# A change to a kernel

A Trainium2 kernel in raw Bass. Each change is traced through the code before it is run; then its result is given, and at the end why.

## The inputs

The reference program's inputs, by name, type and shape:

~~~text
x: float32 [4, 512, 512]
ctx_1024: float32 [4, 512, 256]
L0_attn_w_atten: float32 [1536, 512]
L0_attn_w_proj: float32 [512, 512]
L0_xattn_Wq: float32 [128, 256]
L0_xattn_bq: float32 [128]
L0_xattn_Wk: float32 [128, 256]
L0_xattn_bk: float32 [128]
L0_ffn_W_router: float32 [512, 8]
L0_ffn_We_gate: float32 [8, 512, 352]
L0_ffn_We_up: float32 [8, 512, 352]
L0_ffn_We_down: float32 [8, 352, 512]
L0_ffn_Ws_gate: float32 [512, 704]
L0_ffn_Ws_up: float32 [512, 704]
L0_ffn_Ws_down: float32 [704, 512]
~~~

## The kernel

This version passes the check below. Parts that the changes do not touch are left out, as marked.

~~~python
from contextlib import ExitStack
import numpy as np
import concourse.bass as bass
from concourse import mybir
P = 128
F32 = mybir.dt.float32
F32R = mybir.dt.float32r
I32 = mybir.dt.int32
ALU = mybir.AluOpType
ACT = mybir.ActivationFunctionType
AX_X = mybir.AxisListType.X
BATCHES, TOKENS, DIM = 4, 512, 512
CTX = 256
HEADS, HDIM = 16, 32
EXPERTS, EDIM = 8, 352
SHARED = 2
SLOTS = EXPERTS + SHARED
TT = TOKENS // P
TILES = BATCHES * TT
CC = DIM // P
GROUPS = HEADS * HDIM // P
GH = P // HDIM
STEPS = GROUPS * TT
BT = 256
BA = BT // P
BLOCKS = BATCHES * TOKENS // BT
ROUTED_BLOCKS = 2 * BLOCKS + EXPERTS - 1
SLOT_COLS = (ROUTED_BLOCKS + 1) * BA
GU_SIZE, D_SIZE = SLOTS * 2 * DIM * EDIM, SLOTS * EDIM * DIM
EXP_LAG, DIVIDE_LAG, TURN_LAG, WEIGH_LAG = 1, 2, 3, 4
HCHUNKS = [(f * P, min(P, EDIM - f * P)) for f in range((EDIM + P - 1) // P)]
NF = len(HCHUNKS)
# ... lines 33 to 36 left out
def build(nc, x, ctxT, waT, wpT, wqT, wkT, bq, bk, wr, we, cosT, sinT, out):
    with ExitStack() as stack:
        def sb(name, shape, dt=F32):
            return stack.enter_context(nc.sbuf_tensor(name, shape, dt))
# ... lines 41 to 47 left out
        first_i = sb("first_i", [P, EXPERTS + 1], I32)
        xn3_d = nc.dram_tensor("xn3_d", [BATCHES * TOKENS, DIM], F32).ap()
        token_d = nc.dram_tensor("token_d", [SLOT_COLS * P, 1], I32).ap()
        y_d = nc.dram_tensor("y_d", [(ROUTED_BLOCKS + 1) * BT, DIM], F32).ap()
        attention = stack.enter_context(ExitStack())
        def sb(name, shape, dt=F32):
            return attention.enter_context(nc.sbuf_tensor(name, shape, dt))
# ... lines 55 to 67 stand in the diff
        mx = sb("mx", [P, 2, GH])
        nb = sb("nb", [P, 2, GH])
        sums = sb("sums", [P, 2, GH])
        rsum = sb("rsum", [P, 2, GH])
        ctx_sb = sb("ctx_sb", [P, CTX // P, TOKENS])
        wp_sb = sb("wp_sb", [P, CC, DIM])
# ... lines 74 to 94 left out
        r_sc = sb("r_sc", [P, TT, EXPERTS])
        r_t = sb("r_t", [P, TT, EXPERTS])
        r_m = sb("r_m", [P, TT])
        r_oh = sb("r_oh", [P, TT, EXPERTS])
        attention.close()
        def sb(name, shape, dt=F32):
# ... lines 101 to 110 stand in the diff
        h_lo = sb("h_lo", [P, NF, BT], F32R)
        y_sb = sb("y_sb", [P, BA, DIM])
        class Path:
            def __init__(self, name):
                self.x = sb(name + "_x", [P, BA, DIM])
                self.xT_hi = sb(name + "_xT_hi", [P, CC, BT], F32R)
                self.xT_lo = sb(name + "_xT_lo", [P, CC, BT], F32R)
                self.x_loaded = sem(name + "_x_loaded")
                self.x_turned = sem(name + "_x_turned")
                self.xT_hi_done = sem(name + "_xT_hi_done")
                self.xT_done = sem(name + "_xT_done")
                self.gu_mm = sem(name + "_gu_mm")
                self.sg_done = sem(name + "_sg_done")
                self.h_done = sem(name + "_h_done")
                self.h_hi_done = sem(name + "_h_hi_done")
                self.hT_done = sem(name + "_hT_done")
                self.y_mm = sem(name + "_y_mm")
                self.y_out = sem(name + "_y_out")
        shared = Path("shared")
        picked = sb("picked", [P, 2, 2, DIM])
        pick_i = sb("pick_i", [P, 2, 2], I32)
        tri = sb("tri", [P, P])
        ones = sb("ones", [P, P])
# ... lines 134 to 139 left out
        tots = sb("tots", [P, TILES, EXPERTS])
        before = sb("before", [P, TILES + 1, EXPERTS])
        steps = sb("steps", [P, EXPERTS, BLOCKS - 1])
# ... lines 143 to 145 left out
        first_row = sb("first_row", [P, EXPERTS])
        row = sb("row", [P, TILES, EXPERTS])
        row_k = sb("row_k", [P, 2, TILES])
        place_lo = sb("place_lo", [P, 2, TILES], I32)
        place_hi = sb("place_hi", [P, 2, TILES], I32)
        place_i = sb("place_i", [P, 2, TILES], I32)
        routed = Path("routed")
# ... lines 153 to 158 stand in the diff
        E_MAX, E_EXP, E_DIVIDE, E_TURN, E_COPY = 1, 2, 3, 4, 5
        MIXES = {18: (0,), 19: (1,), 20: (2,), 21: (3,)}
        LN3_TURNS = {24: (0, 1), 26: (2, 3)}
# ... lines 162 to 171 stand in the diff
            group, at = divmod(place, 2 * TT)
            return ((group + 1, QK_PLACES[at]),) if at in QK_PLACES and group + 1 < GROUPS else ()
        x_loaded = sem("x_loaded")
# ... lines 175 to 192 left out
        stacked = sem("stacked")
# ... lines 194 to 203 left out
        proj_mm = sem("proj_mm")
        proj_added = sem("proj_added")
# ... lines 206 to 220 left out
        r_shift = sem("r_shift")
        r_exp = sem("r_exp")
        raw_loaded = sem("raw_loaded")
        hi_made = sem("hi_made")
        lo_made = sem("lo_made")
# ... lines 226 to 228 left out
        count_mm = sem("count_mm")
        d_link = sem("d_link")
# ... lines 231 to 246 left out
        STACK = 2 * 3 * GH * 16
        ROUTER_LINKS = 19
        def weight_chunks(gu, d):
            return ([gu[:, i:i + 2, :] for i in range(0, 2 * CC, 2)] +
                    [d[:, 0:NF - 1, :], d[0:HCHUNKS[-1][1], NF - 1, :]])
        WC = CC + 2
        RAW = 3 * 16
# ... lines 254 to 264 left out
        def _(sp):
            sp.dma_start(acc[:, 0:TT, :], x_v[0]).then_inc(x_loaded, 16)
            def load_context(p):
                sp.wait_ge(aT_done, p * TT)
                sp.dma_start(ctx_sb[:], ctx_v[:, bass.ds(p * NCTX, NCTX), :]).then_inc(ctx_loaded, 16)
            def stack_heads(b, g):
                for i, (stacks, parts) in enumerate(((qs, (rope_b, rope_b, rope_a)), (ks, (rope_b, rope_a, rope_b)))):
                    sp.wait_ge(rope_done, b * (2 * GROUPS) + (2 * g + i + 1))
                    for j, part in enumerate(parts):
                        for h in range(GH):
                            sp.dma_start(stacks[j * HDIM:(j + 1) * HDIM, g % 2, h, :].bitcast(F32),
                                         part[i][h * HDIM:(h + 1) * HDIM, :]).then_inc(stacked, 16)
            def store_xn3(p, ln):
                sp.wait_ge(ln_xn, ln * TT + TT)
                sp.dma_start(xn3_v[:, bass.ds(p * TT, TT), :], xn[:]).then_inc(xn3_stored, 16)
# ... lines 280 to 286 left out
                                 (acc[:, TT:TILES, :], x[TT * P:, :].rearrange("(t p) d -> p t d", p=P))])]
            for loaded, moves in loads:
                if loaded is w_loaded:
# ... lines 290 to 300 stand in the diff
                    stack_heads(b + 1, 0)
            beside(0, None)
            with sp.Fori(1, BATCHES - 1) as b:
                beside(b, b - 1)
# ... lines 305 to 331 stand in the diff
            def store_blocks(e):
                lo, hi = block_range(sp, e)
                with sp.Fori(lo, hi) as j:
                    sp.wait_ge(routed.y_out, j * BA + (BA + 2))
                    sp.dma_start(y_d[bass.ds(j * BT, BT), :].rearrange("(a p) d -> p a d", p=P), y_sb[:])\
                        .then_inc(y_stored, 16)
            with sp.Fori(0, EXPERTS - 1) as e:
# ... lines 339 to 342 left out
            with sp.Fori(total, ROUTED_BLOCKS + 1) as j:
                sp.dma_start(y_d[bass.ds(j * BT, BT), :].rearrange("(a p) d -> p a d", p=P),
                             zero_row[:].unsqueeze(1).to_broadcast([P, BA, DIM])).then_inc(y_stored, 16)
            with sp.Fori(0, BLOCKS) as j:
                sp.wait_ge(shared.x_turned, j * BA + (BLOCKS + 1) * BA)
                load_tokens((j + 1) % BLOCKS)
                sp.wait_ge(tile_done, j + 1)
                sp.dma_start(out_v[:, bass.ds(j * BA, BA), :], acc[:, bass.ds(j * BA, BA), :]).then_inc(stored, 16)
            sp.wait_ge(stored, 16 * BLOCKS)
        @block.gpsimd
        def _(pool):
# ... lines 354 to 376 left out
            pool.wait_ge(r_link, BATCHES * ROUTER_LINKS)
            pool.wait_ge(xn3_stored, 16 * BATCHES + 1)
            nc.gpsimd.memset(table_zero[:], 0).then_inc(consts_b, 1)
            nc.gpsimd.memset(tri[:], 1.0).then_inc(zeroed, 1)
# ... lines 381 to 416 left out
            with pool.Fori(0, BLOCKS) as j:
# ... lines 418 to 420 left out
                nc.gpsimd.tensor_copy(pick_i[:], slot_i[:, :, bass.ds(j * BA, BA)]).then_inc(pick_copied, 1)
# ... lines 422 to 429 left out
        def _(act):
            def copy_turned(dst, ln, tiles):
                for t in tiles:
                    act.wait_ge(ln_tr, ln * TT + t + 1)
                    nc.scalar.copy(dst[:, :, t * P:(t + 1) * P],
                                   ps[:, X_BANK + t % 2, :].rearrange("p (c n) -> p c n", c=CC)).then_inc(ln_xnT, 1)
# ... lines 436 to 442 left out
            def copy_probsT(b, n, h):
# ... lines 444 to 447 left out
                nc.scalar.copy(probsT[n % 2][:, h, 0:w], ps[:, T_BANK + h % 2, 0:w]).then_inc(pT_done, 1)
            def copy_yT(b, n):
                if n % TT == TT - 1:
                    act.wait_ge(pv_mm, b * STEPS + n + 1)
                    nc.scalar.copy(yT[:, n // TT, :], ps[:, O_BANK, :]).then_inc(yT_done, 1)
            def cross(p, ln, place):
                if place == CTX_QK + 1:
                    for i, dst in enumerate((q2, k2)):
                        act.wait_ge(qk2_mm, p * 2 + i + 1)
                        nc.scalar.activation(dst[:], ps[:, X_BANK + i, :], ACT.Identity, bias=bias_sb[:, i:i + 1],
                                             scale=1.0).then_inc(qk2_done, 1)
                copy_turned(xn_xT, ln, LN2_TURNS.get(place - 1, ()))
                for t in ENERGIES.get(place - E_EXP, ()):
                    act.wait_ge(e_nb, p * TT + t + 1)
                    nc.scalar.activation(att[:, t % 2, :], ps[:, X_BANK + t % 2, :], ACT.Exp, bias=a_nb[:, t:t + 1],
                                         scale=1.0, accum_out=a_sums[:, t:t + 1]).then_inc(e_exp, 1)
                for t in ENERGIES.get(place - E_COPY, ()):
                    act.wait_ge(aT_mm, p * TT + t + 1)
                    nc.scalar.copy(attT[:, :, t * P:(t + 1) * P],
                                   ps[:, X_BANK + t % 2, :].rearrange("p (c n) -> p c n", c=TT)).then_inc(aT_done, 1)
                copy_turned(xn_xT, ln + 1, LN3_TURNS.get(place - 1, ()))
# ... lines 469 to 474 stand in the diff
                    nc.scalar.copy(v_sb[:, t, :], ps[:, X_BANK + t % 2, :]).then_inc(v_done, 1)
                for r in range(STEPS + WEIGH_LAG):
                    for h in range(GH):
# ... lines 478 to 481 left out
                        for place in places(r, h):
                            if p is not None:
                                cross(p, b * 3 - 1, place)
# ... lines 485 to 490 stand in the diff
            attend(0, None)
            act.wait_ge(w_loaded, 16 * W_LOADS)
# ... lines 493 to 533 stand in the diff
            with act.Fori(0, EXPERTS // 2) as pair:
                for k in range(2):
                    split(pair * 2 + (k + 2), k)
                    lo, hi = block_range(act, pair * 2 + k)
                    with act.Fori(lo, hi) as j:
                        silu(routed, j)
# ... lines 540 to 542 left out
        def _(pe):
            pe.wait_ge(consts, 3)
            def turn_ln(ln, tiles, free):
                for t in tiles:
# ... lines 547 to 551 left out
                    for c in range(CC):
                        last = nc.tensor.transpose(ps[:, X_BANK + t % 2, c * P:(c + 1) * P], xn[:, t, c * P:(c + 1) * P],
                                                   ident[:])
                    last.then_inc(ln_tr, 1)
            def project_qk(b, g, i):
                e = 2 * g + i
                if not isinstance(b, int) or b or e:
                    pe.wait_ge(qk_used, b * (2 * GROUPS) + e)
                for c in range(CC):
                    col = i * DIM + g * P
                    last = nc.tensor.matmul(ps[:, QK_BANK, :], wa_sb[:, c, col:col + P], xnT[:, c, :],
                                            start=(c == 0), stop=(c == CC - 1))
                last.then_inc(qk_mm, 1)
            def scores(b, n, h):
                g, i = divmod(n, TT)
                w = max((i + 1) * P, 2 * P)
                if h == 0:
                    pe.wait_ge(stacked, b * (GROUPS * STACK) + (g + 1) * STACK)
# ... lines 570 to 574 left out
            def turn_probs(b, n, h):
# ... lines 576 to 578 left out
                for j in range(n % TT + 1):
                    last = nc.tensor.transpose(ps[:, T_BANK + h % 2, j * P:(j + 1) * P],
                                               probs[n % TT][:, h, j * P:(j + 1) * P], ident[:])
                last.then_inc(pT_mm, 1)
            def weigh(b, n, j):
# ... lines 584 to 588 left out
                for h in range(GH):
                    last = nc.tensor.matmul(ps[h * HDIM:(h + 1) * HDIM, O_BANK, i * P:(i + 1) * P],
# ... lines 591 to 595 left out
            def project_out(p, free):
# ... lines 597 to 599 left out
                for t in range(TT):
                    if t >= 2:
                        pe.wait_ge(proj_added, p * TT + t - 1)
                    for c in range(CC):
                        last = nc.tensor.matmul(ps[:, X_BANK + t % 2, :], yT[:, c, t * P:(t + 1) * P], wp_sb[:, c, :],
                                                start=(c == 0), stop=(c == CC - 1))
                    last.then_inc(proj_mm, 1)
            def cross(p, ln, place, free=None):
                if place == CTX_QK:
                    pe.wait_ge(ctx_loaded, p * 16 + 16)
                    pe.wait_ge(free[0], free[1])
                    for i, w in enumerate((wq_sb, wk_sb)):
                        for c in range(NCTX):
                            last = nc.tensor.matmul(ps[:, X_BANK + i, :], w[:, c, :], ctx_sb[:, c, :],
# ... lines 614 to 623 left out
                for t in ENERGIES.get(place - E_TURN, ()):
                    pe.wait_ge(a_ready, p * TT + t + 1)
                    for c in range(TT):
                        last = nc.tensor.transpose(ps[:, X_BANK + t % 2, c * P:(c + 1) * P],
                                                   att[:, t % 2, c * P:(c + 1) * P], ident[:])
                    last.then_inc(aT_mm, 1)
                for t in MIXES.get(place, ()):
# ... lines 631 to 634 left out
                    for c in range(TT):
                        last = nc.tensor.matmul(ps[:, X_BANK + t % 2, :], xn_xT[:, c, t * P:(t + 1) * P], attT[:, c, :],
# ... lines 637 to 639 left out
                if place == ROUTE:
                    pe.wait_ge(ln_xnT, (ln + 1) * TT + TT)
                    for t in range(TT):
                        for c in range(CC):
                            last = nc.tensor.matmul(ps[:, X_BANK, t * EXPERTS:(t + 1) * EXPERTS],
                                                    xn_xT[:, c, t * P:(t + 1) * P], wr_sb[:, c, :],
                                                    start=(c == 0), stop=(c == CC - 1))
                    last.then_inc(r_mm, 1)
            def attend(b, p, last=False):
# ... lines 649 to 652 left out
                for t in range(TT):
                    if t >= 2:
                        pe.wait_ge(v_done, b * TT + t - 1)
                    elif p is not None:
                        pe.wait_ge(proj_added, p * TT + TT - 1 + t)
# ... lines 658 to 690 left out
            attend(0, None)
            pe.wait_ge(w_loaded, 16 * W_LOADS)
            with pe.Fori(1, BATCHES - 1) as b:
# ... lines 694 to 739 stand in the diff
            pe.wait_ge(shared.y_out, (BLOCKS + 1) * BA)
            pe.wait_ge(slots_ready, 1)
            with pe.Fori(0, EXPERTS // 2) as pair:
                for k in range(2):
                    pe.wait_ge(lo_made, pair * (2 * WC) + WC * (k + 2))
# ... lines 745 to 749 left out
            pe.wait_ge(routed.xT_done, total * BA + BA)
            pe.wait_ge(routed.y_out, total * BA + BA)
            pass_wait(pe)
            pe.wait_ge(lo_made, SLOTS * WC)
# ... lines 754 to 756 left out
        def _(dve):
# ... lines 758 to 760 left out
            def normalise(b, ln, stored):
                pass_wait(dve)
                for t in range(TT):
                    nc.vector.bn_stats(stats[:, t, :], acc[:, bass.ds(b * TT + t, 1), :]
                                       .rearrange("p o d -> p (o d)")).then_inc(ln_stats, 1)
                per = 2 * TT
                dve.wait_ge(ln_stats, ln * per + TT)
                pass_wait(dve)
                for t in range(TT):
                    nc.vector.bn_aggr(mv[:, t, :], stats[:, t, :]).then_inc(ln_stats, 1)
                dve.wait_ge(ln_stats, ln * per + per)
                nc.vector.tensor_scalar(veps[:], mv[:, :, 1], EPS, None, ALU.add).then_inc(ln_var, 1)
                if not isinstance(ln, int) or ln:
                    dve.wait_ge(ln_tr, ln * TT)
                if stored is not None:
                    dve.wait_ge(xn3_stored, stored)
                dve.wait_ge(ln_rstd, ln + 1)
                for t in range(TT):
                    nc.vector.tensor_scalar(xn[:, t, :], acc[:, bass.ds(b * TT + t, 1), :]
                                            .rearrange("p o d -> p (o d)"), mv[:, t, 0:1], rstd[:, t:t + 1],
                                            ALU.subtract, ALU.mult).then_inc(ln_xn, 1)
            swap = [i ^ 1 for i in range(32)]
            ROPE_LINKS = 5
            def rope(b, g, i):
                e = 2 * g + i
                if not isinstance(b, int) or b or g:
                    dve.wait_ge(stacked, b * (GROUPS * STACK) + g * STACK)
                links = b * (2 * GROUPS * ROPE_LINKS) + e * ROPE_LINKS
                raw, low, high = ps[:, QK_BANK, :], rope_a[i], rope_b[i]
# ... lines 790 to 823 left out
            def add_to_residual(b, tiles, ready, added):
                for t in tiles:
                    dve.wait_ge(ready, b * TT + t + 1)
                    tile = acc[:, bass.ds(b * TT + t, 1), :].rearrange("p o d -> p (o d)")
                    nc.vector.tensor_tensor(tile, tile, ps[:, X_BANK + t % 2, :], ALU.add).then_inc(added, 1)
                if TT - 1 in tiles:
                    dve.wait_ge(added, b * TT + TT)
            def route(b):
                count = [0]
                def link(ins):
                    count[0] += 1
                    ins.then_inc(r_link, 1)
                    dve.wait_ge(r_link, b * ROUTER_LINKS + count[0])
# ... lines 837 to 841 left out
                nc.vector.tensor_tensor(r_t[:], logits, wide(r_m[:]), ALU.subtract).then_inc(r_shift, 1)
# ... lines 843 to 861 left out
            def cross(p, ln, place):
                for t in ENERGIES.get(place - E_MAX, ()):
                    dve.wait_ge(e_mm, p * TT + t + 1)
                    nc.vector.tensor_reduce(a_mx[:, t:t + 1], ps[:, X_BANK + t % 2, :], AX_X, ALU.max)\
                        .then_inc(e_max, 1)
                    dve.wait_ge(e_max, p * TT + t + 1)
                    nc.vector.tensor_scalar(a_nb[:, t:t + 1], a_mx[:, t:t + 1], -1.0, None, ALU.mult)\
                        .then_inc(e_nb, 1)
                for t in ENERGIES.get(place - E_DIVIDE, ()):
                    dve.wait_ge(e_exp, p * TT + t + 1)
                    nc.vector.reciprocal(a_rsum[:, t:t + 1], a_sums[:, t:t + 1]).then_inc(e_rsum, 1)
                    dve.wait_ge(e_rsum, p * TT + t + 1)
                    nc.vector.tensor_scalar(att[:, t % 2, :], att[:, t % 2, :], a_rsum[:, t:t + 1], None,
                                            ALU.mult).then_inc(a_ready, 1)
                mixed = MIXES.get(place - 1, ())
                add_to_residual(p, mixed, xm_mm, xm_added)
                if TT - 1 in mixed:
# ... lines 879 to 884 stand in the diff
                    normalise(p, b * 3 - 1, None)
                for r in range(STEPS + WEIGH_LAG):
                    for h in range(GH):
# ... lines 888 to 891 left out
                        for place in places(r, h):
                            for g, i in later_group(place - 1):
                                rope(b, g, i)
                            if p is not None:
                                cross(p, b * 3 - 1, place)
                            if place == NEXT_NORM and not last:
                                if p is None:
                                    dve.wait_ge(w_loaded, 16 * W_LOADS)
# ... lines 900 to 905 stand in the diff
                rope(0, 0, i)
            attend(0, None)
# ... lines 908 to 946 stand in the diff
                link(nc.vector.tensor_scalar(nblk[:], nblk[:], 1.0, None, ALU.add))
                for e in range(EXPERTS):
                    link(nc.vector.tensor_tensor(first[:, e + 1:e + 2], first[:, e:e + 1], nblk[:, e:e + 1], ALU.add))
                link(nc.vector.tensor_copy(first_i[:], first[:]))
                link(nc.vector.tensor_scalar(first_row[:], first[:, 0:EXPERTS], float(BT), None, ALU.mult))
                link(nc.vector.tensor_tensor(row[:], within, before[:, 0:TILES, :], ALU.add))
                link(nc.vector.tensor_tensor(row[:], row[:], first_row[:].unsqueeze(1)
                                             .to_broadcast([P, TILES, EXPERTS]), ALU.add))
                for k in range(2):
                    link(nc.vector.tensor_tensor(both[:], onehot[:, k], row[:], ALU.mult))
                    link(nc.vector.tensor_reduce(row_k[:, k, :], both[:], AX_X, ALU.add))
                link(nc.vector.tensor_copy(slot_i[:], row_k[:]))
                link(nc.vector.tensor_scalar(place_lo[:], slot_i[:], P - 1, None, ALU.bitwise_and))
                link(nc.vector.tensor_scalar(place_hi[:], slot_i[:], P.bit_length() - 1, None,
                                             ALU.arith_shift_right))
                nc.vector.scalar_tensor_tensor(out=place_i[:], in0=place_lo[:], scalar=float(SLOT_COLS),
                                               in1=place_hi[:], op0=ALU.mult, op1=ALU.add).then_inc(slots_ready, 1)
            def turn(path, block):
# ... lines 965 to 1000 stand in the diff
                for k in range(2):
                    for i in range(WC):
                        low_part(pair * 2 + (k + 2), k, i)
                    lo, hi = block_range(dve, pair * 2 + k)
                    with dve.Fori(lo, hi) as j:
# ... lines 1006 to 1019 stand in the diff
                    for a in range(BA):
                        if k == 0:
                            dve.wait_ge(pick_loaded[a], j * 32 + 32)
                        tile = tile_of(j, a)
                        nc.vector.scalar_tensor_tensor(
                            out=tile, in0=picked[:, a, k, :], scalar=weight[:, k, bass.ds(j * BA + a, 1)], in1=tile,
                            op0=ALU.mult, op1=ALU.add).then_inc(acc_link, 1)
                    dve.wait_ge(acc_link, j * (2 * BA) + (k + 1) * BA)
# ... lines 1028 to 1066 left out
~~~

## The check

Each version is built for the chip and then run in the instruction-level simulator with its race detector on. The run must end, and the outputs must be finite and agree with the reference within bounds. A version can fail by a data race, a semaphore race, a deadlock, NaN or inf, wrong values, a read of memory that it has not written, or a refusal by the build. The simulator fills memory that was never written with NaN and refuses most reads of bytes that still belong to an earlier tile. The race detector takes semaphore waits and drains, with what follows from them, as order. Queue order serves between TensorE's matmuls and transposes, except in the row-tile case below; on another engine it does not order a compute instruction's write after an earlier compute instruction's read, whatever the distance. It also counts as data races, when nothing orders them, two engines on one PSUM bank and 32-partition quadrant, reads included; two matmuls from different row tiles of one tiling mode into one bank and quadrant; and two Pool instructions in which different Q7 cores both read or both write the same 16 partitions, the cores being counted from each operand's start partition. A wait on an engine's compute instruction covers its earlier compute instructions. Most reads of SBUF or PSUM bytes last written under another tensor's name are refused, padding included.

## Change 1, to the kernel above

~~~diff
--- before.py
+++ after.py
@@ -55,13 +55,15 @@
         wa_sb = sb("wa_sb", [P, CC, 3 * DIM])
         cos_sb = sb("cos_sb", [P, TOKENS])
         sin_sb = sb("sin_sb", [P, TOKENS])
+        xnT = sb("xnT", [P, CC, TOKENS])
+        rope_a = [sb(f"rope_a{i}", [P, TOKENS]) for i in range(2)]
+        rope_b = [sb(f"rope_b{i}", [P, TOKENS]) for i in range(2)]
+        room = 3 * (2 * CC * EDIM + NF * DIM) - (CC * 3 * DIM + 2 * TOKENS + CC * TOKENS + 4 * TOKENS)
+        sb("spare", [P, room])
         mask = sb("mask", [P, TOKENS])
-        xnT = sb("xnT", [P, CC, TOKENS])
         v_sb = sb("v_sb", [P, TT, DIM])
         qs = sb("qs", [3 * HDIM, 2, GH, TOKENS], F32R)
         ks = sb("ks", [3 * HDIM, 2, GH, TOKENS], F32R)
-        rope_a = [sb(f"rope_a{i}", [P, TOKENS]) for i in range(2)]
-        rope_b = [sb(f"rope_b{i}", [P, TOKENS]) for i in range(2)]
         assert WEIGH_LAG == TT
         probs = [sb(f"probs{i}", [P, GH, (i + 1) * P]) for i in range(TT)]
         probsT = [sb(f"probsT{i}", [P, GH, (TT - 1 + i) * P]) for i in range(2)]
@@ -101,10 +103,12 @@
             return stack.enter_context(nc.sbuf_tensor(name, shape, dt))
         gu_raw = sb("gu_raw", [P, 2 * CC, EDIM])
         d_raw = sb("d_raw", [P, NF, DIM])
-        gu_hi = [sb(f"gu_hi{k}", [P, 2 * CC, EDIM], F32R) for k in range(2)]
-        gu_lo = [sb(f"gu_lo{k}", [P, 2 * CC, EDIM], F32R) for k in range(2)]
-        d_hi = [sb(f"d_hi{k}", [P, NF, DIM], F32R) for k in range(2)]
-        d_lo = [sb(f"d_lo{k}", [P, NF, DIM], F32R) for k in range(2)]
+        gu_hi, d_hi, gu_lo, d_lo = [], [], [], []
+        for k in range(2):
+            gu_hi.append(sb(f"gu_hi{k}", [P, 2 * CC, EDIM], F32R))
+            d_hi.append(sb(f"d_hi{k}", [P, NF, DIM], F32R))
+            gu_lo.append(sb(f"gu_lo{k}", [P, 2 * CC, EDIM], F32R))
+            d_lo.append(sb(f"d_lo{k}", [P, NF, DIM], F32R))
         sg = sb("sg", [P, NF, BT])
         hf = sb("hf", [P, NF, BT])
         h_hi = sb("h_hi", [P, NF, BT], F32R)
@@ -153,6 +157,7 @@
         shared.loads, routed.loads = 1, BA
         ps = stack.enter_context(nc.psum_tensor("ps", [P, 8, 512], F32))
         S_BANK, T_BANK, O_BANK, QK_BANK, X_BANK = 0, 2, 4, 5, 6
+        XT_BANK, Y_BANK, COUNT_BANK = 3, 5, 7
         CTX_QK = 0
         LN2_TURNS = {2: (0, 1), 4: (2, 3)}
         ENERGIES = {6: (0, 1), 12: (2, 3)}
@@ -162,10 +167,21 @@
         ROUTE = 28
         CROSS_PLACES = ROUTE + 2
         NEXT_NORM = 27
-        SPLIT_PLACES = (7, 10, 13, 15, 17, 19)
         NEXT_TURNS = {31: (0, 1), 33: (2, 3)}
         NEXT_QK = {35: 0, 37: 1}
+        SPLIT_PLACES = (28, 30, 32, 34, 36, 38)
+        EARLY_BLOCKS, EARLY_PERIOD = 4, 7
+        EARLY_GU = {1: 0, 2: 1, 3: 2}
+        EARLY_TURN = 4
+        EARLY_Y = {7: 0, 9: 1}
+        EARLY_PLACES = (EARLY_BLOCKS - 1) * EARLY_PERIOD + 11
         QK_PLACES = {0: 0, 2: 1}
+        def early(place, steps):
+            for j in range(EARLY_BLOCKS):
+                if place - j * EARLY_PERIOD in steps:
+                    yield j, steps[place - j * EARLY_PERIOD]
+        def later(steps, by):
+            return {place + by: value for place, value in steps.items()}
         def places(step, head):
             return (2 * step + head // 2,) if head % 2 == 1 else ()
         def later_group(place):
@@ -290,11 +306,23 @@
                     stack_heads(0, 0)
                 for dst, src in moves:
                     sp.dma_start(dst, src).then_inc(loaded, 16)
+            gu_v = we[0:GU_SIZE].rearrange("(r p n) -> p r n", p=P, n=EDIM)
+            d_v = we[GU_SIZE:GU_SIZE + D_SIZE].rearrange("(r n) -> r n", n=DIM)
+            def load_weights(s):
+                if not isinstance(s, int) or s:
+                    sp.wait_ge(lo_made, s * WC)
+                f0, fn = HCHUNKS[-1]
+                sp.dma_start(gu_raw[:], gu_v[:, bass.ds(s * (2 * CC), 2 * CC), :]).then_inc(raw_loaded, 16)
+                sp.dma_start(d_raw[:, 0:NF - 1, :], d_v[bass.ds(s * EDIM, (NF - 1) * P), :]
+                             .rearrange("(f p) n -> p f n", p=P)).then_inc(raw_loaded, 16)
+                sp.dma_start(d_raw[0:fn, NF - 1, :], d_v[bass.ds(s * EDIM + f0, fn), :]).then_inc(raw_loaded, 16)
             def beside(b, p, last=False):
                 if p is not None:
                     load_context(p)
                 for g in range(1, GROUPS):
                     stack_heads(b, g)
+                if last:
+                    load_weights(0)
                 if p is not None:
                     store_xn3(p, b * 3)
                 if not last:
@@ -305,27 +333,19 @@
             beside(BATCHES - 1, BATCHES - 2, last=True)
             def load_tokens(block):
                 sp.dma_start(shared.x[:], xn3_v[:, bass.ds(block * BA, BA), :]).then_inc(shared.x_loaded, 16)
-            gu_v = we[0:GU_SIZE].rearrange("(r p n) -> p r n", p=P, n=EDIM)
-            d_v = we[GU_SIZE:GU_SIZE + D_SIZE].rearrange("(r n) -> r n", n=DIM)
-            def load_weights(s):
-                if not isinstance(s, int) or s:
-                    sp.wait_ge(lo_made, s * WC)
-                f0, fn = HCHUNKS[-1]
-                sp.dma_start(gu_raw[:], gu_v[:, bass.ds(s * (2 * CC), 2 * CC), :]).then_inc(raw_loaded, 16)
-                sp.dma_start(d_raw[:, 0:NF - 1, :], d_v[bass.ds(s * EDIM, (NF - 1) * P), :]
-                             .rearrange("(f p) n -> p f n", p=P)).then_inc(raw_loaded, 16)
-                sp.dma_start(d_raw[0:fn, NF - 1, :], d_v[bass.ds(s * EDIM + f0, fn), :]).then_inc(raw_loaded, 16)
             load_context(BATCHES - 1)
             sp.wait_ge(yT_done, BATCHES * GROUPS)
-            load_weights(0)
             load_tokens(0)
+            load_weights(1)
+            for j in range(EARLY_BLOCKS):
+                sp.wait_ge(shared.x_turned, j * BA + BA)
+                load_tokens(j + 1)
             store_xn3(BATCHES - 1, BATCHES * 3 - 1)
-            load_weights(1)
             sp.wait_ge(consts_b, 6)
             sp.dma_start(token_d.rearrange("(p n) o -> p (n o)", p=P), table_zero[:]).then_inc(table_cleared, 16)
             sp.wait_ge(xn3_stored, 16 * BATCHES + 1)
             load_weights(2)
-            with sp.Fori(0, BLOCKS) as j:
+            with sp.Fori(EARLY_BLOCKS, BLOCKS) as j:
                 sp.wait_ge(shared.x_turned, j * BA + BA)
                 load_tokens((j + 1) % BLOCKS)
             sp.wait_ge(slots_ready, 1)
@@ -469,6 +489,9 @@
                 if place == ROUTE + 1:
                     act.wait_ge(r_shift, p + 1)
                     nc.scalar.activation(r_sc[:], r_t[:], ACT.Exp).then_inc(r_exp, 1)
+            def high_part(n, buf, i):
+                src, dst = weight_chunks(gu_raw, d_raw)[i], weight_chunks(gu_hi[buf], d_hi[buf])[i]
+                nc.scalar.copy(dst, src).then_inc(hi_made, 1)
             def attend(b, p, last=False):
                 for t in range(TT):
                     act.wait_ge(v_mm, b * TT + t + 1)
@@ -485,6 +508,11 @@
                             if place - 1 in NEXT_TURNS and not last:
                                 act.wait_ge(qk_mm, b * (2 * GROUPS) + 2 * GROUPS)
                                 copy_turned(xnT, b * 3 + 1, NEXT_TURNS[place - 1])
+                            if place in SPLIT_PLACES and last:
+                                if place == SPLIT_PLACES[0]:
+                                    act.wait_ge(raw_loaded, RAW)
+                                    act.wait_ge(stacked, BATCHES * GROUPS * STACK)
+                                high_part(0, 0, SPLIT_PLACES.index(place))
                     if 0 <= r - WEIGH_LAG < STEPS:
                         copy_yT(b, r - WEIGH_LAG)
             copy_turned(xnT, 0, range(TT))
@@ -493,41 +521,46 @@
             with act.Fori(1, BATCHES - 1) as b:
                 attend(b, b - 1)
             attend(BATCHES - 1, BATCHES - 2, last=True)
-            def high_part(n, buf, i):
-                src, dst = weight_chunks(gu_raw, d_raw)[i], weight_chunks(gu_hi[buf], d_hi[buf])[i]
-                nc.scalar.copy(dst, src).then_inc(hi_made, 1)
             def split(n, buf):
                 act.wait_ge(slot_done, n - 1)
                 act.wait_ge(raw_loaded, n * RAW + RAW)
                 for i in range(WC):
                     high_part(n, buf, i)
-            for place in range(CROSS_PLACES):
-                cross(BATCHES - 1, 3 * BATCHES - 2, place)
-                if place in SPLIT_PLACES:
-                    if place == SPLIT_PLACES[0]:
-                        act.wait_ge(raw_loaded, RAW)
-                    high_part(0, 0, SPLIT_PLACES.index(place))
             def turn(path, block):
                 for a in range(BA):
                     act.wait_ge(path.x_turned, block * BA + a + 1)
                     nc.scalar.copy(path.xT_hi[:, :, a * P:(a + 1) * P],
-                                   ps[:, 3 + a, :].rearrange("p (c n) -> p c n", c=CC)).then_inc(path.xT_hi_done, 1)
+                                   ps[:, XT_BANK + a, :].rearrange("p (c n) -> p c n", c=CC)).then_inc(path.xT_hi_done, 1)
+            def silu_chunk(path, j, f):
+                fn = HCHUNKS[f][1]
+                act.wait_ge(path.gu_mm, j * NF + f + 1)
+                nc.scalar.activation(sg[0:fn, f, :], ps[0:fn, f, 0:BT], ACT.Silu).then_inc(path.sg_done, 1)
+            def hidden_high(path, j, f):
+                fn = HCHUNKS[f][1]
+                act.wait_ge(path.h_done, j * NF + NF + f + 1)
+                nc.scalar.copy(h_hi[0:fn, f, :], hf[0:fn, f, :]).then_inc(path.h_hi_done, 1)
             def silu(path, j):
                 for f in range(NF + 1):
                     if f < NF:
-                        fn = HCHUNKS[f][1]
-                        act.wait_ge(path.gu_mm, j * NF + f + 1)
-                        nc.scalar.activation(sg[0:fn, f, :], ps[0:fn, f, 0:BT], ACT.Silu).then_inc(path.sg_done, 1)
+                        silu_chunk(path, j, f)
                     if f >= 1:
-                        fn = HCHUNKS[f - 1][1]
-                        act.wait_ge(path.h_done, j * NF + NF + f)
-                        nc.scalar.copy(h_hi[0:fn, f - 1, :], hf[0:fn, f - 1, :]).then_inc(path.h_hi_done, 1)
+                        hidden_high(path, j, f - 1)
                 turn(path, j + 1)
             turn(shared, 0)
+            for place in range(EARLY_PLACES):
+                cross(BATCHES - 1, 3 * BATCHES - 2, place)
+                for j, f in early(place, later(EARLY_GU, 1)):
+                    silu_chunk(shared, j, f)
+                for j, f in early(place, later(EARLY_GU, 2)):
+                    hidden_high(shared, j, f)
+                for j, _ in early(place, {EARLY_TURN + 1: 0}):
+                    turn(shared, j + 1)
+            for j in range(EARLY_BLOCKS, EARLY_BLOCKS + 2):
+                silu(shared, j)
             act.wait_ge(raw_loaded, 2 * RAW)
             for i in range(WC):
                 high_part(1, 1, i)
-            with act.Fori(0, BLOCKS) as j:
+            with act.Fori(EARLY_BLOCKS + 2, BLOCKS) as j:
                 silu(shared, j)
             turn(routed, 0)
             act.wait_ge(slots_ready, 1)
@@ -694,46 +727,65 @@
                 attend(b, b - 1)
             attend(BATCHES - 1, BATCHES - 2, last=True)
             project_out(BATCHES - 1, [(r_shift, BATCHES - 1), (ln_xnT, (3 * BATCHES - 3) * TT + TT)])
-            for place in range(CROSS_PLACES):
-                cross(BATCHES - 1, 3 * BATCHES - 2, place, (proj_added, BATCHES * TT))
-            pe.wait_ge(r_shift, BATCHES)
             def turn(path, block):
                 pe.wait_ge(path.x_loaded, block * (16 * path.loads) + 16 * path.loads)
                 for a in range(BA):
                     for c in range(CC):
-                        last = nc.tensor.transpose(ps[:, 3 + a, c * P:(c + 1) * P], path.x[:, a, c * P:(c + 1) * P],
+                        last = nc.tensor.transpose(ps[:, XT_BANK + a, c * P:(c + 1) * P], path.x[:, a, c * P:(c + 1) * P],
                                                    ident[:])
                     last.then_inc(path.x_turned, 1)
+            def gate_up(path, j, buf, f):
+                f0, fn = HCHUNKS[f]
+                pe.wait_ge(path.h_done, j * NF + f + 1)
+                for m in range(2):
+                    terms = [(w, xT, m * CC + c, c) for w, xT in ((gu_hi[buf], path.xT_hi), (gu_lo[buf], path.xT_hi),
+                                                                  (gu_hi[buf], path.xT_lo)) for c in range(CC)]
+                    for i, (w, xT, r, c) in enumerate(terms):
+                        last = nc.tensor.matmul(ps[0:fn, f, m * BT:(m + 1) * BT], w[:, r, f0:f0 + fn], xT[:, c, :],
+                                                start=(i == 0), stop=(i == len(terms) - 1))
+                last.then_inc(path.gu_mm, 1)
+            def down(buf, f, a, bank):
+                fn = HCHUNKS[f][1]
+                for i, (h, w) in enumerate(((h_hi, d_hi[buf]), (h_hi, d_lo[buf]), (h_lo, d_hi[buf]))):
+                    last = nc.tensor.matmul(ps[:, bank, :], h[0:fn, f, a * P:(a + 1) * P], w[0:fn, f, :],
+                                            start=(f == 0 and i == 0), stop=(f == NF - 1 and i == 2),
+                                            skip_group_check=True)
+                return last
             def expert(path, j, buf):
                 pe.wait_ge(path.xT_done, j * BA + BA)
-                for f, (f0, fn) in enumerate(HCHUNKS):
-                    pe.wait_ge(path.h_done, j * NF + f + 1)
-                    for m in range(2):
-                        terms = [(w, xT, m * CC + c, c) for w, xT in ((gu_hi[buf], path.xT_hi), (gu_lo[buf], path.xT_hi),
-                                                                      (gu_hi[buf], path.xT_lo)) for c in range(CC)]
-                        for i, (w, xT, r, c) in enumerate(terms):
-                            last = nc.tensor.matmul(ps[0:fn, f, m * BT:(m + 1) * BT], w[:, r, f0:f0 + fn], xT[:, c, :],
-                                                    start=(i == 0), stop=(i == len(terms) - 1))
-                    last.then_inc(path.gu_mm, 1)
+                for f in range(NF):
+                    gate_up(path, j, buf, f)
                 turn(path, j + 1)
                 pe.wait_ge(path.y_out, j * BA + BA)
-                for f, (f0, fn) in enumerate(HCHUNKS):
+                for f in range(NF):
                     pe.wait_ge(path.hT_done, j * NF + f + 1)
                     for a in range(BA):
-                        for i, (h, w) in enumerate(((h_hi, d_hi[buf]), (h_hi, d_lo[buf]), (h_lo, d_hi[buf]))):
-                            last = nc.tensor.matmul(ps[:, 5 + a, :], h[0:fn, f, a * P:(a + 1) * P], w[0:fn, f, :],
-                                                    start=(f == 0 and i == 0), stop=(f == NF - 1 and i == 2),
-                                                    skip_group_check=True)
+                        last = down(buf, f, a, Y_BANK + a)
                         if f == NF - 1:
                             last.then_inc(path.y_mm, 1)
+            turn(shared, 0)
+            for place in range(EARLY_PLACES):
+                cross(BATCHES - 1, 3 * BATCHES - 2, place, (proj_added, BATCHES * TT))
+                for j, f in early(place, EARLY_GU):
+                    if f == 0:
+                        pe.wait_ge(lo_made, WC)
+                        pe.wait_ge(shared.xT_done, j * BA + BA)
+                    gate_up(shared, j, 0, f)
+                for j, _ in early(place, {EARLY_TURN: 0}):
+                    turn(shared, j + 1)
+                for j, a in early(place, EARLY_Y):
+                    pe.wait_ge(shared.hT_done, j * NF + NF)
+                    pe.wait_ge(shared.y_out, j * BA + (BA + a))
+                    for f in range(NF):
+                        last = down(0, f, a, Y_BANK)
+                    last.then_inc(shared.y_mm, 1)
+            pe.wait_ge(r_shift, BATCHES)
             pe.wait_ge(consts_b, 6)
-            turn(shared, 0)
             pe.wait_ge(both_done, 1)
             flat = both[:].rearrange("p t e -> p (t e)")
-            nc.tensor.matmul(ps[:, 7, 0:P], tri[:], flat, start=True, stop=True)
-            nc.tensor.matmul(ps[:, 7, P:2 * P], ones[:], flat, start=True, stop=True).then_inc(count_mm, 1)
-            pe.wait_ge(lo_made, WC)
-            with pe.Fori(0, BLOCKS) as j:
+            nc.tensor.matmul(ps[:, COUNT_BANK, 0:P], tri[:], flat, start=True, stop=True)
+            nc.tensor.matmul(ps[:, COUNT_BANK, P:2 * P], ones[:], flat, start=True, stop=True).then_inc(count_mm, 1)
+            with pe.Fori(EARLY_BLOCKS, BLOCKS) as j:
                 expert(shared, j, 0)
             pe.wait_ge(shared.xT_done, (BLOCKS + 1) * BA)
             turn(routed, 0)
@@ -879,6 +931,11 @@
                     normalise(p, ln + 1, None)
                 if place == ROUTE + 1:
                     route(p)
+            def low_part(n, buf, i):
+                dve.wait_ge(hi_made, n * WC + (i + 1))
+                src, high, dst = (weight_chunks(gu, d)[i] for gu, d in
+                                  ((gu_raw, d_raw), (gu_hi[buf], d_hi[buf]), (gu_lo[buf], d_lo[buf])))
+                nc.vector.tensor_tensor(dst, src, high.bitcast(F32), ALU.subtract).then_inc(lo_made, 1)
             def attend(b, p, last=False):
                 if p is not None:
                     add_to_residual(p, range(TT), proj_mm, proj_added)
@@ -900,6 +957,8 @@
                                 normalise(b + 1, b * 3 + 1, None if p is None else b * 16 + 1)
                             if place - 1 in NEXT_QK and not last:
                                 rope(b + 1, 0, NEXT_QK[place - 1])
+                            if place in SPLIT_PLACES and last:
+                                low_part(0, 0, SPLIT_PLACES.index(place))
             normalise(0, 0, None)
             dve.wait_ge(tables_loaded, 32)
             for i in range(2):
@@ -908,39 +967,31 @@
             with dve.Fori(1, BATCHES - 1) as b:
                 attend(b, b - 1)
             attend(BATCHES - 1, BATCHES - 2, last=True)
-            add_to_residual(BATCHES - 1, range(TT), proj_mm, proj_added)
-            normalise(BATCHES - 1, 3 * BATCHES - 2, 16 * (BATCHES - 1) + 1)
-            def low_part(n, buf, i):
-                dve.wait_ge(hi_made, n * WC + (i + 1))
-                src, high, dst = (weight_chunks(gu, d)[i] for gu, d in
-                                  ((gu_raw, d_raw), (gu_hi[buf], d_hi[buf]), (gu_lo[buf], d_lo[buf])))
-                nc.vector.tensor_tensor(dst, src, high.bitcast(F32), ALU.subtract).then_inc(lo_made, 1)
-            for place in range(CROSS_PLACES):
-                cross(BATCHES - 1, 3 * BATCHES - 2, place)
-                if place - 1 in SPLIT_PLACES:
-                    low_part(0, 0, SPLIT_PLACES.index(place - 1))
             for k in range(2):
                 dve.nop().then_inc(picked_used[k], 1)
             for path in (shared, routed):
                 dve.nop().then_inc(path.h_done, NF)
                 dve.nop().then_inc(path.y_out, BA)
             dve.nop().then_inc(y_stored, 16)
-            def dispatch():
-                count = [0]
-                def link(ins):
-                    count[0] += 1
-                    ins.then_inc(d_link, 1)
-                    dve.wait_ge(d_link, count[0])
+            add_to_residual(BATCHES - 1, range(TT), proj_mm, proj_added)
+            normalise(BATCHES - 1, 3 * BATCHES - 2, 16 * (BATCHES - 1) + 1)
+            count = [0]
+            def link(ins):
+                count[0] += 1
+                ins.then_inc(d_link, 1)
+                dve.wait_ge(d_link, count[0])
+            within = ps[:, COUNT_BANK, 0:P].rearrange("p (t e) -> p t e", e=EXPERTS)
+            def count_tokens():
                 dve.wait_ge(xn3_stored, 16 * BATCHES + 1)
                 nc.vector.tensor_tensor(both[:], onehot[:, 0], onehot[:, 1], ALU.add).then_inc(both_done, 1)
                 link(nc.vector.memset(before[:, 0, :], 0.0))
                 link(nc.vector.memset(first[:, 0:1], 0.0))
                 dve.wait_ge(count_mm, 1)
                 dve.wait_ge(consts_b, 6)
-                within = ps[:, 7, 0:P].rearrange("p (t e) -> p t e", e=EXPERTS)
-                link(nc.vector.tensor_copy(tots[:], ps[:, 7, P:2 * P].rearrange("p (t e) -> p t e", e=EXPERTS)))
+                link(nc.vector.tensor_copy(tots[:], ps[:, COUNT_BANK, P:2 * P].rearrange("p (t e) -> p t e", e=EXPERTS)))
                 for t in range(TILES):
                     link(nc.vector.tensor_tensor(before[:, t + 1, :], before[:, t, :], tots[:, t, :], ALU.add))
+            def place_experts():
                 link(nc.vector.tensor_tensor(more[:], before[:, TILES, :].unsqueeze(2)
                                              .to_broadcast([P, EXPERTS, BLOCKS - 1]), steps[:], ALU.is_gt))
                 link(nc.vector.tensor_reduce(nblk[:], more[:], AX_X, ALU.add))
@@ -965,36 +1016,56 @@
                 for a in range(BA):
                     dve.wait_ge(path.xT_hi_done, block * BA + a + 1)
                     cols = slice(a * P, (a + 1) * P)
-                    nc.vector.tensor_tensor(path.xT_lo[:, :, cols], ps[:, 3 + a, :].rearrange("p (c n) -> p c n", c=CC),
+                    nc.vector.tensor_tensor(path.xT_lo[:, :, cols], ps[:, XT_BANK + a, :].rearrange("p (c n) -> p c n", c=CC),
                                             path.xT_hi[:, :, cols].bitcast(F32), ALU.subtract).then_inc(path.xT_done, 1)
+            def gate_by_up(path, j, f):
+                fn = HCHUNKS[f][1]
+                dve.wait_ge(path.sg_done, j * NF + f + 1)
+                nc.vector.tensor_tensor(hf[0:fn, f, :], sg[0:fn, f, :], ps[0:fn, f, BT:2 * BT], ALU.mult)\
+                    .then_inc(path.h_done, 1)
+            def hidden_low(path, j, f):
+                fn = HCHUNKS[f][1]
+                dve.wait_ge(path.h_hi_done, j * NF + f + 1)
+                nc.vector.tensor_tensor(h_lo[0:fn, f, :], hf[0:fn, f, :], h_hi[0:fn, f, :].bitcast(F32),
+                                        ALU.subtract).then_inc(path.hT_done, 1)
             def expert(path, j, put):
                 for f in range(NF + 1):
                     if f < NF:
-                        fn = HCHUNKS[f][1]
-                        dve.wait_ge(path.sg_done, j * NF + f + 1)
-                        nc.vector.tensor_tensor(hf[0:fn, f, :], sg[0:fn, f, :], ps[0:fn, f, BT:2 * BT], ALU.mult)\
-                            .then_inc(path.h_done, 1)
+                        gate_by_up(path, j, f)
                     if f >= 1:
-                        fn = HCHUNKS[f - 1][1]
-                        dve.wait_ge(path.h_hi_done, j * NF + f)
-                        nc.vector.tensor_tensor(h_lo[0:fn, f - 1, :], hf[0:fn, f - 1, :],
-                                                h_hi[0:fn, f - 1, :].bitcast(F32), ALU.subtract)\
-                            .then_inc(path.hT_done, 1)
+                        hidden_low(path, j, f - 1)
                 turn(path, j + 1)
                 for a in range(BA):
                     dve.wait_ge(path.y_mm, j * BA + a + 1)
                     put(a)
             def tile_of(j, a):
                 return acc[:, bass.ds(j * BA + a, 1), :].rearrange("p o d -> p (o d)")
+            def adder(j, bank):
+                def add(a):
+                    tile = tile_of(j, a)
+                    nc.vector.tensor_tensor(tile, tile, ps[:, bank(a), :], ALU.add).then_inc(shared.y_out, 1)
+                return add
             turn(shared, 0)
-            dispatch()
+            for place in range(EARLY_PLACES):
+                for j, a in early(place, later(EARLY_Y, 1)):
+                    dve.wait_ge(shared.y_mm, j * BA + a + 1)
+                    adder(j, lambda a: Y_BANK)(a)
+                cross(BATCHES - 1, 3 * BATCHES - 2, place)
+                for j, f in early(place, later(EARLY_GU, 1)):
+                    gate_by_up(shared, j, f)
+                for j, f in early(place, later(EARLY_GU, 2)):
+                    hidden_low(shared, j, f)
+                for j, _ in early(place, {EARLY_TURN + 1: 0}):
+                    turn(shared, j + 1)
+            count_tokens()
+            j = EARLY_BLOCKS
+            expert(shared, j, adder(j, lambda a: Y_BANK + a))
+            place_experts()
+            expert(shared, j + 1, adder(j + 1, lambda a: Y_BANK + a))
             for i in range(WC):
                 low_part(1, 1, i)
-            with dve.Fori(0, BLOCKS) as j:
-                def add(a):
-                    tile = tile_of(j, a)
-                    nc.vector.tensor_tensor(tile, tile, ps[:, 5 + a, :], ALU.add).then_inc(shared.y_out, 1)
-                expert(shared, j, add)
+            with dve.Fori(EARLY_BLOCKS + 2, BLOCKS) as j:
+                expert(shared, j, adder(j, lambda a: Y_BANK + a))
             dve.nop().then_inc(slot_done, 1)
             turn(routed, 0)
             with dve.Fori(0, EXPERTS // 2) as pair:
@@ -1006,14 +1077,14 @@
                         def store(a):
                             if a == 0:
                                 dve.wait_ge(y_stored, j * 16 + 16)
-                            nc.vector.tensor_copy(y_sb[:, a, :], ps[:, 5 + a, :]).then_inc(routed.y_out, 1)
+                            nc.vector.tensor_copy(y_sb[:, a, :], ps[:, Y_BANK + a, :]).then_inc(routed.y_out, 1)
                         expert(routed, j, store)
                     dve.nop().then_inc(slot_done, 1)
             dve.wait_ge(shared.y_out, (BLOCKS + 1) * BA)
             with dve.Fori(0, BLOCKS) as j:
                 def add(a):
                     tile = tile_of(j, a)
-                    nc.vector.tensor_tensor(tile, tile, ps[:, 5 + a, :], ALU.add).then_inc(shared.y_out, 1)
+                    nc.vector.tensor_tensor(tile, tile, ps[:, Y_BANK + a, :], ALU.add).then_inc(shared.y_out, 1)
                 expert(shared, j + BLOCKS, add)
                 dve.wait_ge(shared.y_out, j * BA + (BLOCKS + 2) * BA)
                 for k in range(2):
~~~

### Trace

1. Hunks in order.
- Attention tensors are reordered. A `spare` of `room` columns goes in before `mask`.
- `gu_hi`, `d_hi`, `gu_lo`, `d_lo` are allocated one buffer index at a time.
- New bank names are XT 3/4, Y 5 and COUNT 7. `SPLIT_PLACES` has new values and the EARLY tables are new.
- SP: `load_weights(0)` moves into the last `beside`. `load_weights(1)` comes before four early token loads. The later loop starts at block 4.
- ACT: buffer 0 is split inside the last `attend`. Early SiLU and `h_hi` work runs beside `cross`. `high_part(1, ...)` moves behind blocks 4 and 5.
- PE: in the early schedule `gate_up`, `turn` and `down` use banks 0-2, 3/4 and 5. The count matmuls use bank 7.
- DVE: early `gate_by_up`, `hidden_low` and adds are new, `dispatch` is cut in two, and `low_part(1, ...)` moves behind `expert(5)`.

2. Layout, in fp32 columns from the start of the attention region. `wa_sb` is 0-6144, cos/sin reach 7168, `xnT` 9216, `rope_a` 10240 and `rope_b` 11264. `room` = 3*(2816+1536) - 11264 = 1792, so `mask` starts at 13056. Then `v_sb` ends at 15616, `qs` 19712, `ks` 23808, `probs` 28928 and `probsT` 32512. In the second layout, raw ends at 4352, hi0 at 8704, lo0 at 13056 and the buffer 1 set at 21760. `sg` ends at 22528, `hf` 23296, `h_hi` 24064, `h_lo` 24832, `y_sb` 25856, `shared_x` 26880 and the two `xT` at 28928. Early work therefore stays below `probsT`, and `ctx_sb` from about 32544 is untouched. The growth is 7168 B; the full total depends on lines left out.

3. Does `load_weights(0)` hit live `wa_sb`? It follows `stack_heads(3, 3)`, whose last wait is `rope_done` 3*8+8 = 32. That covers the last batch-3 projections. ACT then waits `raw_loaded` 48 and `stacked` at `BATCHES * GROUPS * STACK`, so the rope tensors have been read before lo0 covers them. Group 3 is roped by place 19, ahead of place 28. Places reach 39, so 38 exists. This closes.

4. Do `shared.x` and `xT` hit live `probs`? `sp.wait_ge(yT_done, BATCHES * GROUPS)` needs all weighing finished, hence all turning of `probs`. Closed. For DRAM, blocks 0-3 belong to batches 0 and 1, and `normalise(3, 7, 33)` has seen those stores. Block 4 belongs to batch 2. It is loaded after `x_turned` 8, which lies behind `xT_done`, which lies behind the DVE wait `xn3_stored` 49. Closed.

5. Banks in the early phase: gate/up uses 0-2, turning 3/4, output 5, cross 6/7. `down(0, f, a, Y_BANK)` waits `y_out` 2j+2+a, with 2 given by the nop. For j=0, a=1 it needs 3, which the add at DVE place 8 gives. Bank 5 is safe.

6. Is `h_hi` free when block 1 writes it? There is one `h_hi` for all blocks. The places around the handover are:
- PE 7: `down(0, f, 0)`.
- PE 8: `gate_up(1, f=0)`, giving `gu_mm` 4.
- PE 9: `gate_up(1, f=1)`, giving `gu_mm` 5, and after it in the same place `down(0, f, 1)`, which reads `h_hi[0:fn, f, 128:256]` and ends with `y_mm` 2.
- DVE 8: waits `y_mm` 1. DVE 9: `gate_by_up(1, 0)` waits `sg_done` 4 and takes `h_done` from 6 to 7. DVE 10: only here waits `y_mm` 2.
- ACT 9: `silu_chunk(1, 0)` waits `gu_mm` 4. ACT 10: `silu_chunk(1, 1)` waits `gu_mm` 5, then `hidden_high(1, 0)` waits `h_done` 1*3+3+0+1 = 7 and copies into `h_hi[0:fn, 0, :]`.

7. Does anything carry `y_mm` 2 to ACT by then? `gu_mm` 5 covers PE only up to `gate_up(1, 1)`, which precedes `down(0, f, 1)`. `h_done` 7 comes from DVE place 9, ahead of its wait on `y_mm` 2. `cross` on ACT at place 10 looks up ENERGIES at 8 and 5, LN2_TURNS at 9 and LN3_TURNS at 9, and finds none. `cross` on DVE at place 9 finds ENERGIES 6 and waits `e_exp`, from ACT, which follows `cross` work issued at PE place 6, and `e_rsum`, from DVE itself. No path exists. The f=0 matmuls of `down(0, f, 1)` read columns that ACT may be overwriting. The Trainium skill's overview states that engines synchronise only through semaphores.

8. The other chunks: `hidden_high(1, 1)` at ACT 11 follows `silu_chunk(1, 2)`, which waits `gu_mm` 6 from PE 10, after `down(0, f, 1)`. Ordered. `hidden_low(1, 0)` at DVE 10 follows the wait on `y_mm` 2, so `h_lo` is safe. `hf` is rewritten only after `h_hi_done` was seen and after `hidden_low` of block 0, whose `hT_done` PE took; ACT's `h_hi_done` covers its own read. The old `expert` waited both `y_mm` before the next block's `gate_by_up`, which guarded `h_hi`. The early schedule has that guard for f=1 and f=2 only. The same offsets recur at blocks 2 and 3.

9. The SP chain past the early part. Tokens issued before `load_weights(2)` are block 0 and then j+1 = 1..4, so `x_loaded` reaches 80. `load_weights(2)` waits `lo_made` 2*6 = 12. Six come from `low_part(0, ...)`; the next six come from `low_part(1, 1, i)`, which DVE reaches only after `expert(4)` and `expert(5)`.

10. PE in `expert(shared, 4, 0)` calls `turn(shared, 5)`, which waits `x_loaded` 5*16+16 = 96. That load is the first in `sp.Fori(EARLY_BLOCKS, BLOCKS)`, behind `load_weights(2)`. DVE `expert(4)` calls `turn(path, 5)` and waits `xT_hi_done`, from ACT, from `x_turned`, from PE. So SP waits for DVE, DVE for ACT, ACT for PE and PE for SP. ACT also holds `high_part(1, 1, i)` behind `silu` of blocks 4 and 5. This cycle is certain once block 4 is reached.

11. Remaining places: `COUNT_BANK` 7 is used after `cross` is over and `r_shift` is awaited. `place_experts` reads `within` from bank 7 after `expert(4)`, and experts write banks 0-6, so the bytes survive. The moved nops for `h_done` and `y_out` precede every early wait that needs them, and PE does not depend on them before `gate_up`.

12. Two faults stand. The unordered write of `h_hi` chunk 0 against the block 0 output matmuls comes at early place 10, on every schedule, since no wait orders the pair. The SP-DVE-ACT-PE cycle is equally certain but is met only at block 4. With the race detector active during the run, the data race is forecast as the first failure, with the deadlock behind it.

Verdict before the run: it fails with a data race (chance of passing: 2 in 100).

### Result

The version failed with a data race.

~~~text
RaceCondition: Single-core race (core 0)
WRITE(h_hi) without proper synchronization with prior op READ(h_hi) which is PE instruction #2289, but this WRITE is only synchronized with PE instructions through #2287.
Prior Instruction I-5293 :  PE Matmult out=[dt.float32@ps_set+2560:[[4096, 128], [1, 512]]] in=[dt.float32r@d_lo0_set:[[1536, 128], [1, 512]], dt.float32r@h_hi_set+128:[[768, 128], [1, 128]]] start_tensor_calc=False stop_tensor_calc=False tile_size=(128, 128) tile_position=(0, 0) 
Current Instruction I-2096 : ACT TensorCopy wait:S[shared_h_done]>=7 out=[dt.float32r@h_hi_set:[[768, 128], [1, 256]]] in=[dt.float32@hf_set:[[768, 128], [1, 256]]]  update:S[shared_h_hi_done]++1
~~~

## Trying a fix

Steps 6 and 7 found this: ACT's `h_done` 7 copy rewrites `h_hi`, ordered through PE #2287 only, while #2289 reads it at bank 5. ACT needs `y_mm` 2j before chunk 0. Steps 9 and 10 add the deadlock: tokens 5 and 6 must precede `load_weights(2)`.

~~~diff
--- before.py
+++ after.py
@@ -345,6 +345,9 @@
             sp.dma_start(token_d.rearrange("(p n) o -> p (n o)", p=P), table_zero[:]).then_inc(table_cleared, 16)
             sp.wait_ge(xn3_stored, 16 * BATCHES + 1)
+            for j in range(EARLY_BLOCKS, EARLY_BLOCKS + 2):
+                sp.wait_ge(shared.x_turned, j * BA + BA)
+                load_tokens(j + 1)
             load_weights(2)
-            with sp.Fori(EARLY_BLOCKS, BLOCKS) as j:
+            with sp.Fori(EARLY_BLOCKS + 2, BLOCKS) as j:
                 sp.wait_ge(shared.x_turned, j * BA + BA)
                 load_tokens((j + 1) % BLOCKS)
@@ -553,4 +556,6 @@
                     silu_chunk(shared, j, f)
                 for j, f in early(place, later(EARLY_GU, 2)):
+                    if j and f == 0:
+                        act.wait_ge(shared.y_mm, j * BA)
                     hidden_high(shared, j, f)
                 for j, _ in early(place, {EARLY_TURN + 1: 0}):
~~~

The wait covers both output matmul groups of the previous block; PE issues them one place earlier and needs nothing that ACT does after the wait, so no cycle arises. Tokens 5 and 6 are loaded after `xn3_stored` 65, and their `x_turned` waits of 10 and 12 can be met before `lo_made` 12. Token 7 comes after the split of buffer 1. No SBUF is added. A race in left-out lines or the later phase remains possible. Chance of passing: 85 in 100.

The patched version passed the check.

The run confirms both hunks together, in the simulator only and not on a chip; neither was run alone. The patch cures the race: chunk 0's copy gives up overlap with the previous block's remaining output matmuls. PE issues only the second of the two output groups one place before that wait; it issues the first at place 7, three places before. Matmul #2289 reads `h_hi` in SBUF; bank 5 is where it writes. By the code, ordering the `EARLY_Y` loop ahead of `gate_up` on PE would also order chunk 0's copy; that was not run. The "must precede" of the cause holds while `high_part(1, 1, i)` stays behind block 5 on ACT or `low_part(1, 1, i)` stays behind `expert(5)` on DVE; both halves of that split would have to move instead, which was not run.

## Why change 1 failed

The deciding rule, from the Trainium skill's overview, is that different engines are ordered only by semaphores. It calls unsynchronised access to the same memory a real hazard, so a late PE on a chip could read block 1 values.

In the passing kernel DVE waited both `y_mm` before the next block's `gate_by_up`, and `hidden_high` waits on that block's `h_done`.

The second fault has its own rule: a queue's blocking wait holds back every later load, including one that its release needs.

The trace in hindsight. The forecast was right. Steps 6 and 7 decided the race; they name the buffer, the chunk and the missing path that the message reports.

The second fault of steps 9 and 10 recounts correctly: five token loads give `x_loaded` 80, `turn(shared, 5)` needs 96, and SP stands at `lo_made` 12 while DVE has supplied 6. The deadlock was not seen in a run, since the race stopped the version first. The patched version does not have it, because blocks 5 and 6 are loaded before `load_weights(2)`.

The full space total of step 2 rested on left-out lines. The patched version passes with the same allocation, which settles that doubt for the build.

To carry over. When a loop body is hand-staggered across blocks that share one buffer, check for each chunk that the new writer's waits cover the previous block's last read, taken in the issue order of the engine that reads. Where loads move around a queue's blocking wait, count the loads issued before it against those that its release needs.
